# A change to a kernel

A Trainium2 kernel in raw Bass. Each change is traced through the code before it is run; then its result is given, and at the end why.

## The inputs

From the reference program:

~~~python
kernel_name = 'mk_gnn_ffn_d1_gnn_r16_15f1ed'
~~~

The reference program's inputs, by name, type and shape:

~~~text
x: float32 [3125, 256]
src: int32 [50000]
dst: int32 [50000]
L0_gnn_W: float32 [256, 2048]
L0_gnn_att_src: float32 [8, 256]
L0_gnn_att_dst: float32 [8, 256]
L0_gnn_bias: float32 [256]
L0_ffn_router_w: float32 [8, 256]
L0_ffn_w1: float32 [8, 256, 256]
L0_ffn_b1: float32 [8, 256]
L0_ffn_w2: float32 [8, 256, 256]
L0_ffn_b2: float32 [8, 256]
~~~

## The kernel

This version passes the check below. Parts that the changes do not touch are left out, as marked.

~~~python
from contextlib import ExitStack
import concourse.bass as bass
from concourse import mybir
F32 = mybir.dt.float32
I32 = mybir.dt.int32
U8 = mybir.dt.uint8
ALU = mybir.AluOpType
ACT = mybir.ActivationFunctionType
AX_X = mybir.AxisListType.X
PE, POOL = mybir.EngineType.PE, mybir.EngineType.Pool
P = 128
BIG = 1e30
# ... lines 13 to 17 left out
EXP_LOW = -87.0
LOG2E = 1.4426950408889634
ROUND = 12582912.0
EXP2_COEF = [1.53533621e-04, 1.33988746e-03, 9.61843736e-03, 5.55033247e-02, 2.40226479e-01, 6.93147203e-01]
CHUNKS = 16
BLK = 128
# ... lines 24 to 27 left out
HOME = 32
UNIT = 2
SPREAD = 20
OVER = SPREAD - UNIT
# ... lines 32 to 34 left out
TURN_BLOCKS = 4
# ... lines 36 to 46 left out
AGG_RING = 3
# ... lines 48 to 51 left out
def gat_moe_kernel(nc, x, src, dst, W, att_src, att_dst, gnn_bias, router_w, w1, b1, w2, b2, out):
# ... lines 53 to 56 left out
    TILES = -(-N // P)
    FULL = N // P
    LAST = N - FULL * P
    NB = -(-E // (BLK * 2 * QUAD)) * 2 * QUAD
    EP = NB * BLK
    TURN_ROWS = NB // TURN_BLOCKS
    RUN = TURN_BLOCKS * BLK
    TURN_LAST = E - (TURN_ROWS - 1) * RUN
    HOMES = P // HOME
    LAST_WHOLE = LAST // 16 * 16
    TURN_WHOLE = TURN_ROWS // 16 * 16
    NS = TILES * HOMES
    GB = CHUNKS * GROUP_KB
    ROOM = 2 * GB
    GROUPS = len(GROUP_PLAN)
    WHOLE = sum(kb == GROUP_KB for kb, _ in GROUP_PLAN)
# ... lines 73 to 78 left out
    PIECES = 2 * CHUNKS + 1
    assert TURN_BLOCKS * TURN_ROWS == NB and 0 < TURN_LAST <= RUN and TURN_ROWS <= P
    assert LOOK_UPS[-1][1] == TILES and H * CHUNKS == P and D == 2 * P and C == D and N < TILES * P
    assert first_of[GROUPS] == NB and LOOPED % 2 == 0 and LAST_BLOCKS % (2 * QUAD) == 0 and SLOT0 % QUAD == 0
    assert all(kb == GROUP_KB and ch == CHUNKS for kb, ch in GROUP_PLAN[:WHOLE])
    assert all(kb * ch == SHORT for kb, ch in GROUP_PLAN[WHOLE:-1]) and SHORT == SPREAD_RING * QUAD
    assert all((first_of[g] + SLOT0) % ROOM + first_of[g + 1] - first_of[g] <= ROOM for g in range(GROUPS - 2, GROUPS))
    assert SLOTS * H <= 512 and 2 * GB % (SPREAD_RING * QUAD) == 0 and TILES % UNROLL == 0 and NS % ACC_RING == 1
    BANK = 512 // (UNIT * H)
    MAX_PLACE = (ACC_RING - 1) * BANK + HOME // UNIT - 1
    assert MAX_PLACE < 128 and UNIT == 2 and BANK == 32 and NS < 128
# ... lines 90 to 102 left out
    assert FIRST_JOBS <= -(-(2 * (FIRST_TILES * P - P + LAST) - NX * (P - 1)) // P) and FIRST_TILES % UNROLL == 0 and FIRST_TILES <= TN_RING
    assert Y_RING == len(BASE_STORES) and BASE_STORES[-1][1] == TILES - UNROLL
# ... lines 105 to 107 left out
    assert N <= NOBODY
    slot_table = nc.dram_tensor("slot_table", [SLOT_ROWS + 2 * P, SLOT], F32).ap()
    MIRROR = TILES * P - 1
    with ExitStack() as ctx:
# ... lines 112 to 133 left out
        assert o <= RING
# ... lines 135 to 141 left out
        assert at_w1 + 4 * D <= at_W and at_raw0 + 2 * RAW <= at_x and at_agg0 + AGG <= RING
        assert at_x <= (first_of[WHOLE - 1] + SLOT0) % ROOM * ROW + GB * ROW
# ... lines 144 to 153 left out
        assert o <= at_x
# ... lines 155 to 162 left out
        assert o <= at_agg1
# ... lines 164 to 169 left out
        ahead_of = ring[0:1, o:o + N2 * len(FIVES) * NX].rearrange("p (j b) -> p j b", b=len(FIVES) * NX)
        o += N2 * len(FIVES) * NX
        assert o <= at_w1
        SCAN = GL + 5
        NSCAN = 11
        STAGE = HOME_COLS
        arena = sb("arena", [P, SPREAD_RING * QUAD * SPREAD * H + NSCAN * SCAN + ACC_RING * STAGE + NB * H])
        o = 0
        spread = arena[0:BLK, o:o + SPREAD_RING * QUAD * SPREAD * H].rearrange("p (q n) -> p q n", n=SPREAD * H)
        starts_in = arena[0:TURN_ROWS, o:o + RUN * H]
# ... lines 180 to 186 stand in the diff
        dst_keys = arena[0:TURN_ROWS, o:o + RUN].bitcast(I32)
        o += NSCAN * SCAN
        edges_i = arena[0:TURN_ROWS, o:o + 2 * RUN].bitcast(I32).rearrange("p (a n) -> p a n", a=2)
        edges_end = arena[TURN_ROWS // 32 * 32:TURN_ROWS, o:o + 2 * RUN].bitcast(I32)
        edges_f = arena[0:TURN_ROWS, o + 2 * RUN:o + 4 * RUN].rearrange("p (a n) -> p a n", a=2)
        assert 4 * RUN <= ACC_RING * STAGE
        stage = [arena[:, o + j * STAGE:o + (j + 1) * STAGE] for j in range(ACC_RING)]
        o += ACC_RING * STAGE
        score_d = arena[0:BLK, o:o + NB * H].rearrange("p (b h) -> p b h", h=H)
        home_f, first_f, even_f, slot_f, last_home_f, extra_f, row_f = (
# ... lines 197 to 200 left out
        assert 8 * NB <= NB * H
        assert RUN * H + 2 * NB <= SPREAD_RING * QUAD * SPREAD * H and RUN * H <= NSCAN * SCAN
# ... lines 203 to 217 left out
        assert o <= ARENA
        tT = [sb(f"tT{j}", [P, 2, P]) for j in range(2)]
        zero_rows = sb("zero_rows", [P, SLOT])
        start_rows = sb("start_rows", [TURN_ROWS, H])
        start_idx = sb("start_idx", [TURN_ROWS, 1], I32)
# ... lines 223 to 225 left out
        hot_room = sb("hot", [BLK, GB * SPREAD])
        hot = hot_room[:, :].rearrange("p (s d) -> p s d", d=SPREAD)
        same_node = hot_room[0:TURN_ROWS, 0:RUN]
# ... lines 229 to 232 left out
        ids = sb("ids", [P, HOME])
# ... lines 234 to 269 left out
        for n in (keep_cols, GL - BLK, SHORT * SPREAD, LAST_BLOCKS * SPREAD):
            spare.append(early[:, at:at + n])
            at += n
        assert at <= dead * H
        early_hot = [spare[n][0:BLK, :].rearrange("p (s d) -> p s d", d=SPREAD) for n in (2, 3)]
# ... lines 275 to 279 left out
        node_keys = sb("node_keys", [P, TILES])
        row_places = sb("row_places", [TURN_ROWS, 1], I32)
# ... lines 282 to 292 left out
        chunk_sel = sb("chunk_sel", [P, CHUNKS])
# ... lines 294 to 296 left out
        piece_in = sb("piece_in", [P, 6, CHUNKS])
# ... lines 298 to 304 left out
        piece_out = sb("piece_out", [P, 2, CHUNKS])
# ... lines 306 to 337 left out
        job_i = sb("job_i", [P, JOBS], I32)
        job_wait = sb("job_wait", [1, JOBS, CLOSE], I32)
        five_at = sb("five_at", [1, len(FIVES), NX])
        job_w = [sb(f"job_w{j}", [P, 2]) for j in range(3)]
        dest_wide = sb("dest_wide", [P, NX])
        banks = ctx.enter_context(nc.psum_tensor("banks", [P, 8, 512], F32))
        bank = [banks[:, j, :] for j in range(8)]
        xsT_bank = [bank[0], bank[3]]
        h_bank = [bank[1], bank[2]]
        y_bank = [bank[4], bank[5]]
        columns = banks[:, :, :].rearrange("p (k b) n -> p k (b n)", k=2)
# ... lines 349 to 354 stand in the diff
        in_edges, in_W, in_small = sem("in_edges"), sem("in_W"), sem("in_small")
        in_att = [sem(f"in_att{a}") for a in range(2)]
        edges_pad, keys_ready, dst_stored = sem("edges_pad"), sem("keys_ready"), sem("dst_stored")
        in_nodes = [sem(f"in_nodes{i}") for i in range(TILES // UNROLL)]
        in_proj_w, in_weights = sem("in_proj_w"), sem("in_weights")
        whole_done = sem("whole_done")
        dve_chain, pool_chain = sem("dve_chain"), sem("pool_chain")
        pool_mark = sem("pool_mark")
        consts_ready, moe_consts = sem("consts_ready"), sem("moe_consts")
        x_pad, node_pad = sem("x_pad"), sem("node_pad")
        edges_ready, edgesT_done, idx_ready = sem("edges_ready"), sem("edgesT_done"), sem("idx_ready")
# ... lines 366 to 379 left out
        filled_ready, score_dT_done, score_d_ready = sem("filled_ready"), sem("score_dT_done"), sem("score_d_ready")
# ... lines 381 to 386 left out
        alpha_scan, alphaT_done, alpha_ready, rescaled = (
            sem("alpha_scan"), sem("alphaT_done"), sem("alpha_ready"), sem("rescaled"))
# ... lines 389 to 418 left out
        def turned_bank(t):
            return bank[4 + t % 2] if t < TILES - UNROLL else bank[(7, 5)[t % 2]]
# ... lines 421 to 440 left out
        def blocks_of(g):
            return chunks_of(g) * kb_of(g)
        def got_of(g):
            return g % 2 if g < GROUPS - 2 else g - GROUPS + 4
        def got_by(g):
            return 16 * sum(blocks_of(i) for i in range(g + 1) if got_of(i) == got_of(g))
        block = ctx.enter_context(nc.Block())
        @block.sync
        def _(sp):
            for a, ends_of in ((1, dst), (0, src)):
                sp.dma_start(edges_i[0:TURN_WHOLE, a, :], ends_of[0:TURN_WHOLE * RUN].rearrange("(i n) -> i n", n=RUN))\
                    .then_inc(in_edges, 16)
            sp.wait_ge(edges_pad, 1)
            for a, ends_of in ((1, dst), (0, src)):
                for i in range(TURN_WHOLE, TURN_ROWS):
                    n = min(RUN, E - i * RUN)
                    sp.dma_start(edges_i[i:i + 1, a, 0:n], ends_of[i * RUN:i * RUN + n].rearrange("(i n) -> i n", i=1))\
# ... lines 458 to 466 left out
            sp.dma_start(starts_table[0:EP, :].rearrange("(i n) h -> i (n h)", n=RUN), starts_in)\
                .then_inc(starts_zeroed, 16)
            def load_scan(g):
# ... lines 470 to 475 left out
                line = dst_scan[g % 2]
                if g == 0:
                    sp.dma_start(line[0:H, 1:n + 2], bass.AP(tensor=dst_table.tensor, offset=0, ap=[[0, H], [1, n + 1]]))\
                        .then_inc(in_scan[g % 2], 16)
                    sp.dma_start(line[H:H * ch, 0:n + 2], bass.AP(tensor=dst_table.tensor, offset=n - 1, ap=[[n, ch - 1], [0, H], [1, n + 2]]))\
                        .then_inc(in_scan[g % 2], 16)
                elif g < GROUPS - 1:
                    sp.dma_start(line[0:H * ch, 0:n + 2], bass.AP(tensor=dst_table.tensor, offset=at - 1, ap=[[n, ch], [0, H], [1, n + 2]]))\
                        .then_inc(in_scan[g % 2], 16)
                else:
                    sp.dma_start(line[0:H * (ch - 1), 0:n + 2],
                                 bass.AP(tensor=dst_table.tensor, offset=at - 1, ap=[[n, ch - 1], [0, H], [1, n + 2]]))\
                        .then_inc(in_scan[g % 2], 16)
                    sp.dma_start(line[H * (ch - 1):H * ch, 0:n + 1], bass.AP(tensor=dst_table.tensor, offset=EP - n - 1, ap=[[0, H], [1, n + 1]]))\
# ... lines 490 to 504 left out
            sp.dma_start(starts_in, starts_table[0:EP, :].rearrange("(i n) h -> i (n h)", n=RUN))\
# ... lines 506 to 586 left out
        def _(pool):
            count = [0]
            def link(ins):
                count[0] += 1
                ins.then_inc(pool_chain, 1)
                pool.wait_ge(pool_chain, count[0])
# ... lines 593 to 599 left out
            pool.tensor_copy(ids[:, :], ids_i[:, :]).then_inc(consts_ready, 1)
            pool.wait_ge(consts_ready, 2)
            link(pool.tensor_scalar(node_keys[:, :], node_ids[:, :], -1.0, float(MIRROR), ALU.mult, ALU.add))
            link(pool.tensor_scalar(node_half[:, 0:TILES], node_keys[:, :], 0.5, None, ALU.subtract))
            pool.tensor_scalar(node_half[:, TILES:], node_keys[:, :], 0.5, None, ALU.add).then_inc(consts_ready, 1)
            link(pool.iota(row_places[:, :], pattern=[[0, 1]], base=TURN_ROWS - 1, channel_multiplier=-1))
# ... lines 606 to 615 left out
            pool.indirect_dma_start(dst_table.rearrange("(i n) -> i n", n=RUN), bass.IndirectOffsetOnAxis(row_places[:, 0:1], 0),
# ... lines 617 to 649 left out
            def far_blocks(g):
                pool.wait_ge(alpha_ready, g + 1)
                is_far = pool.value_load(far[0:1, g:g + 1], min_val=0, max_val=2 * NS)
                with pool.If(is_far > 0):
                    before_g = pool.value_load(far_before[0:1, g:g + 1], min_val=0, max_val=NB)
                    with pool.Fori(0, blocks_of(g) // 2) as s:
                        for j in range(2):
# ... lines 657 to 659 left out
                            pool.tensor_copy(far_rows[:, j, :].unsqueeze(1),
# ... lines 661 to 665 left out
                            with pool.If(more > 0):
                                with pool.Fori(0, more) as d:
# ... lines 668 to 670 left out
                                    to = pool.snap((at + d) % NS)
                                    pool.tensor_tensor(extra_rel[:, :], dst_far[:, bass.ds(b, 1)],
                                                       home_at[0:BLK, bass.ds(to, 1)], ALU.subtract)\
                                        .then_inc(extra_rel_ready, 1)
                                    pool.wait_ge(extra_rel_ready, n + 1)
                                    pool.tensor_tensor(extra_hot[:, 0, :], ids[0:BLK, :],
                                                       extra_rel[:, 0:1].to_broadcast([BLK, HOME]),
                                                       ALU.subtract).then_inc(extra_rel_ready2, 1)
# ... lines 679 to 683 left out
                                    pool.tensor_tensor(
                                        extra[:, bass.ds(n % 2, 1), :].rearrange("p o (d h) -> p o d h", h=H),
                                        extra_hot[:, :, :].unsqueeze(3).to_broadcast([BLK, 1, HOME, H]),
                                        alpha[:, bass.ds(b, 1), :].unsqueeze(2).to_broadcast([BLK, 1, HOME, H]),
# ... lines 688 to 706 left out
            for g in range(2, GROUPS - 1):
                far_blocks(g - 2)
                gather(g, 0, blocks_of(g))
# ... lines 710 to 712 left out
            gather(GROUPS - 1, now, blocks_of(GROUPS - 1))
# ... lines 714 to 785 left out
        def _(pe):
# ... lines 787 to 791 left out
            for a in (1, 0):
                for r in range(TURN_BLOCKS):
                    m = pe.transpose(bank[a][:, r * TURN_ROWS:(r + 1) * TURN_ROWS], edges_f[:, a, r * BLK:(r + 1) * BLK],
                                     ident[0:TURN_ROWS, 0:TURN_ROWS])
            m.then_inc(edgesT_done, 1)
            pe.wait_ge(dst_ready, 1)
            pe.matmul(bank[7][:, 0:NB], ones_row[0:1, :], dst_far[0:1, :], start=True, stop=True).then_inc(first_bc_done, 1)
            pe.matmul(bank[3][0:1, 0:NB], ident[:, BLK - 1:BLK], dst_far[:, :], start=True, stop=True).then_inc(last_row_done, 1)
            def turn_x(pair):
                if pair >= len(TURNED_BANKS):
                    pe.wait_ge(xT_ready, pair - len(TURNED_BANKS) + 1)
                for t in range(2 * pair, min(TILES, 2 * pair + 2)):
                    i = t // UNROLL
                    pe.wait_ge(in_x[i], 16 * (1 if i < TILES // UNROLL - 1 else 3))
                    for k in range(2):
                        at = t % 2 * D + k * P
                        m = pe.transpose(bank[TURNED_BANKS[pair % len(TURNED_BANKS)]][:, at:at + P], xn[:, t, k * P:(k + 1) * P],
                                         ident[:, :])
                m.then_inc(xT_done, 1)
            def mean_va(a):
                pe.wait_ge(va_summed, a + 1)
                for k in range(2):
                    m = pe.matmul(bank[(1, 3)[a]][:, 0:H], ones_sq[:, :], va[:, k, a * H:(a + 1) * H], start=(k == 0), stop=(k == 1))
                m.then_inc(va_mean_done, 1)
            def score(a, t):
                for k in range(2):
                    m = pe.matmul(bank[a][:, t * H:(t + 1) * H], xT[:, t, k * P:(k + 1) * P], va[:, k, a * H:(a + 1) * H],
# ... lines 819 to 840 left out
            for to, row in ((4, even_f), (5, home_f), (6, last_home_f)):
                m = pe.matmul(bank[to][:, 0:NB], ones_row[0:1, :], row[0:1, :], start=True, stop=True)
            m.then_inc(home_bc_done, 1)
            pe.wait_ge(step_cols_ready, 1)
            for c in range(2):
                m = pe.transpose(bank[2][0:1, c * P:(c + 1) * P], step_cols[:, c:c + 1], ident[:, :])
            m.then_inc(step_row_done, 1)
            for h in range(H):
                pe.wait_ge(filled_ready, h + 1)
                for r in range(TURN_BLOCKS):
                    m = pe.transpose(bank[h][:, r * TURN_ROWS:(r + 1) * TURN_ROWS], filled_in[:, h, r * BLK:(r + 1) * BLK],
                                     ident[0:TURN_ROWS, 0:TURN_ROWS])
# ... lines 853 to 855 left out
            def add_block(at, lhs, weights):
                for k in range(2):
                    m = pe.matmul(columns[:, k, bass.ds(at * (UNIT * H), SPREAD * H)], lhs[:, k * P:(k + 1) * P], weights,
                                  start=False, stop=True, skip_group_check=True)
                return m
            def turn_scores(g, kb):
                pe.wait_ge(e_ready, g + 1)
                for k in range(kb):
                    m = pe.transpose(turn_bank[:, k * BLK:(k + 1) * BLK], edge_e[:, k, :], ident[:, :])
                m.then_inc(eT_done, 1)
            def gather_pieces(g, chunks):
                pe.wait_ge(pieces_ready, g + 1)
                pe.matmul(turn_bank[0:H, JOIN_AT:JOIN_AT + 6 * CHUNKS], head_sel[0:H * chunks, :], piece_in[0:H * chunks, :, :],
# ... lines 869 to 873 left out
            def turn_alpha(g, kb, chunks):
                pe.wait_ge(alpha_scan, g + 1)
                to = alpha_bank[:, 0:chunks * kb * H].rearrange("p (c k h) -> p k c h", k=kb, h=H)
                for k in range(kb):
                    m = pe.transpose(to[:, k, :, :], buf_X[0:H * chunks, k * BLK:(k + 1) * BLK], ident[0:H * chunks, 0:H * chunks])
# ... lines 879 to 945 left out
            gather_pieces(0, CHUNKS)
            return_pieces(0)
            turn_alpha(0, GROUP_KB, CHUNKS)
# ... lines 949 to 953 left out
            for g in range(LOOPED, GROUPS):
                if g == GROUPS - 1:
                    pe.drain().then_inc(whole_done, 1)
                group(g, first_of[g] // QUAD, slot_of(first_of[g]), first_of[g] // QUAD % SPREAD_RING, blocks_of(g), min(g + 1, GROUPS - 1),
# ... lines 958 to 961 left out
            def project(t):
# ... lines 963 to 969 left out
                for k in range(2):
                    for h in range(H):
                        m = pe.matmul(bank[proj_bank(t)][:, 0:D], aggt[t % AGG_RING][:, k * H + h, :], W_sb[:, k, h * C:(h + 1) * C],
# ... lines 973 to 984 left out
            def router(s, t):
# ... lines 986 to 988 left out
                for k in range(2):
                    m = pe.matmul(bank[6][:, s * NX:(s + 1) * NX], tT[t % 2][:, k, :], router_sb[:, k, :],
                                  start=(k == 0), stop=(k == 1))
                m.then_inc(logit_done, 1)
            def positions(q):
                pe.wait_ge(taken_ready, q + 1)
                t1 = (q + 1) * UNROLL
                if t1 in (FIRST_TILES, TILES):
                    pe.matmul(bank[7][:, COUNTS], ones_sq[:, :], taken[:, t1, :], start=True, stop=True)
                pe.matmul(bank[7][:, POSITIONS], before_me[:, :], pick_tmp[:, :, :], start=True, stop=False)
                pe.matmul(bank[7][:, POSITIONS], ones_sq[:, :], taken[:, q * UNROLL:t1, :],
# ... lines 1000 to 1070 left out
        def _(act):
# ... lines 1072 to 1076 left out
            def count_blocks(n):
                if n >= 2:
                    act.wait_ge(blocks_counted, n - 1)
                act.activation(count_junk[n % 2], bank[7][:, 0:NB], ACT.Sign, bias=node_half[:, n:n + 1], scale=-1.0,
                               accum_out=counted[:, n:n + 1]).then_inc(blocks_counted, 1)
            for pair in range((TILES + 1) // 2):
# ... lines 1083 to 1086 left out
                act.copy(xT[:, t0:t1, :].rearrange("p t d -> p (t d)"),
                         bank[TURNED_BANKS[pair % len(TURNED_BANKS)]][:, 0:(t1 - t0) * D]).then_inc(xT_ready, 1)
            for n in range(TILES, 2 * TILES):
                count_blocks(n)
            for h in range(H):
                act.wait_ge(score_dT_done, h + 1)
                act.copy(score_d[:, :, h].rearrange("p (i r) -> p r i", r=TURN_BLOCKS),
                         bank[h][:, 0:NB].rearrange("p (r i) -> p r i", r=TURN_BLOCKS)[:, :, ::-1]).then_inc(score_d_ready, 1)
            act.wait_ge(score_d_ready, H)
            act.wait_ge(zeros_ready, 1)
            act.wait_ge(steps_ready, 1)
            for r in range(ACC_RING):
                act.copy(bank[r], zeros[:, 0:1].to_broadcast([P, 512]))
                act.copy(bank[r + 4], zeros[:, 0:1].to_broadcast([P, 512])).then_inc(acc_free, 1)
# ... lines 1101 to 1104 left out
            for v in range(NS):
# ... lines 1106 to 1118 left out
                act.copy(views[0], zeros[:, 0:1].to_broadcast([P, SLOTS * H]))
                act.wait_ge(drained, 2 * v + 2)
                act.copy(views[1], zeros[:, 0:1].to_broadcast([P, SLOTS * H])).then_inc(acc_free, 1)
                act.dma_start(agg_table[v], stage[j]).then_inc(stage_out[j], 16)
            act.wait_ge(in_small, 16 * 5)
            def own_part(t):
# ... lines 1125 to 1130 left out
                to = aggt[t % AGG_RING].rearrange("p (k h) (v n) -> p k h v n", k=2, n=HOME)[:, :, :, ::-1, ::-1]
                for k in range(2):
                    a = act.copy(to[:, k, :, :, OVER:HOME],
# ... lines 1134 to 1190 left out
        def _(dve):
            count = [0]
            def link(ins):
                count[0] += 1
                ins.then_inc(dve_chain, 1)
                dve.wait_ge(dve_chain, count[0])
            def inv_sqrt(chained, y, var, t, half_v):
                chained(dve.tensor_scalar(half_v, var, LN_EPS, None, ALU.add))
                chained(dve.tensor_single_scalar(t.bitcast(I32), half_v.bitcast(I32), 1, op=ALU.arith_shift_right))
                chained(dve.tensor_scalar(y.bitcast(I32), t.bitcast(I32), -1.0, RSQRT_MAGIC, ALU.mult, ALU.add))
                chained(dve.tensor_scalar(half_v, half_v, -0.5, None, ALU.mult))
                for _ in range(NEWTON_STEPS):
# ... lines 1203 to 1212 stand in the diff
                    link(dve.scalar_tensor_tensor(q, q, c, r, ALU.add, ALU.mult))
                link(dve.scalar_tensor_tensor(to, q, 1.0, u, ALU.add, ALU.mult))
            dve.memset(edges_end, N).then_inc(edges_pad, 1)
            dve.memset(zeros[:, :], 0.0).then_inc(zeros_ready, 1)
            link(dve.memset(ones_row[:, :], 1.0))
            dve.memset(starts_in, 0.0).then_inc(zero_ready, 1)
            dve.wait_ge(in_edges, 16 * 2 * (1 + TURN_ROWS - TURN_WHOLE))
            link(dve.tensor_scalar(edges_f[:, 1, :], edges_i[:, 1, ::-1], -1.0, float(MIRROR), ALU.mult, ALU.add))
            dve.tensor_copy(edges_f[:, 0, :], edges_i[:, 0, ::-1]).then_inc(edges_ready, 1)
            dve.tensor_copy(dst_keys, edges_f[:, 1, :]).then_inc(keys_ready, 1)
            dve.wait_ge(edgesT_done, 1)
            dve.tensor_copy(dst_far[:, :].rearrange("p (i r) -> p r i", r=TURN_BLOCKS),
                            bank[1][:, 0:NB].rearrange("p (r i) -> p r i", r=TURN_BLOCKS)[:, :, ::-1]).then_inc(dst_ready, 1)
            dve.tensor_copy(idx[:, :].rearrange("p (i r) -> p r i", r=TURN_BLOCKS),
                            bank[0][:, 0:NB].rearrange("p (r i) -> p r i", r=TURN_BLOCKS)[:, :, ::-1]).then_inc(idx_ready, 1)
# ... lines 1228 to 1235 left out
            def center_va(a):
                dve.wait_ge(va_mean_done, a + 1)
                some = va[:, :, a * H:(a + 1) * H]
                dve.scalar_tensor_tensor(some, bank[(1, 3)[a]][:, 0:H].unsqueeze(1).to_broadcast([P, 2, H]), -1.0 / D, some,
                                         ALU.mult, ALU.add).then_inc(va_ready, 1)
            def scale_scores(a):
                dve.wait_ge(score_done, a + 1)
                dve.tensor_tensor(score_all[:, :, a * H:(a + 1) * H], bank[a][:, 0:TILES * H].rearrange("p (t h) -> p t h", h=H),
                                  rstd[:, :].unsqueeze(2).to_broadcast([P, TILES, H]), ALU.mult).then_inc(score_ready, 1)
# ... lines 1245 to 1248 left out
            link(dve.tensor_copy(start_idx[:, :], edges_i[:, 1, RUN - 1:RUN]))
            dve.wait_ge(edges_ready, 1)
            link(dve.memset(same_node[:, 0:1], 0.0))
            link(dve.tensor_tensor(same_node[:, 1:RUN], edges_f[:, 1, 1:RUN], edges_f[:, 1, 0:RUN - 1], ALU.is_equal))
# ... lines 1253 to 1256 left out
            link(dve.tensor_copy(last_i[:, :], bank[3][0:1, 0:NB]))
# ... lines 1258 to 1266 left out
            link(dve.tensor_tensor(half[:, :], stats[:, :, 1], stats[:, :, 4], ALU.subtract))
# ... lines 1268 to 1272 left out
            for t in range(TILES):
                if t % 2 == 0:
                    dve.wait_ge(xT_done, t // 2 + 1)
                dve.tensor_scalar(xn[:, t, :], xn[:, t, :], mean[:, t:t + 1], rstd[:, t:t + 1],
                                  ALU.subtract, ALU.mult).then_inc(xn_ready, 1)
# ... lines 1278 to 1296 left out
            link(dve.tensor_single_scalar(row_tmp[:, :], last_i[:, :], 5, op=ALU.arith_shift_right))
            link(dve.tensor_copy(last_home_f[:, :], row_tmp[:, :]))
            link(dve.tensor_single_scalar(row_tmp[:, :], first_i[:, :], -UNIT, op=ALU.bitwise_and))
            link(dve.tensor_copy(even_f[:, :], row_tmp[:, :]))
            link(dve.tensor_copy(extra_f[:, :], last_i[:, :]))
            link(dve.tensor_tensor(extra_f[:, :], extra_f[:, :], even_f[:, :], ALU.subtract))
            link(dve.tensor_scalar(extra_f[:, :], extra_f[:, :], float(SPREAD), None, ALU.is_ge))
            link(dve.tensor_tensor(last_home_f[:, :], last_home_f[:, :], home_f[:, :], ALU.subtract))
            link(dve.scalar_tensor_tensor(extra_f[:, :], last_home_f[:, :], 1.0, extra_f[:, :], ALU.add, ALU.mult))
            link(dve.scalar_tensor_tensor(last_home_f[:, :], extra_f[:, :], -1.0, home_f[:, :], ALU.add, ALU.add))
            dve.sem_inc(home_row_ready, 1)
# ... lines 1308 to 1318 stand in the diff
            link(dve.scalar_tensor_tensor(inside[:, 0, :], block_of[:, :], float(BLK), inside[:, 0, :], ALU.mult, ALU.add))
            link(dve.tensor_copy(starts_at[:, :], inside[:, 0, :]))
            link(dve.tensor_single_scalar(starts_at[:, :], starts_at[:, :], 9, op=ALU.arith_shift_right))
            link(dve.tensor_copy(block_of[:, :], starts_at[:, :]))
            link(dve.scalar_tensor_tensor(inside[:, 0, :], block_of[:, :], -2.0 * RUN, inside[:, 0, :], ALU.mult, ALU.add))
            link(dve.tensor_scalar(inside[:, 0, :], inside[:, 0, :], float((TURN_ROWS - 1) * RUN), None, ALU.add))
            link(dve.tensor_tensor(inside[:, 0, :], inside[:, 0, :], trash_at[:, :], ALU.subtract))
            link(dve.tensor_tensor(inside[:, 0, :], inside[:, 0, :], inside[:, 1, :], ALU.mult))
            link(dve.tensor_tensor(inside[:, 0, :], inside[:, 0, :], trash_at[:, :], ALU.add))
            dve.tensor_copy(starts_at[:, :], inside[:, 0, :]).then_inc(starts_ready, 1)
            scale_scores(1)
            link(dve.tensor_copy(extras[:, :], extra_f[:, :]))
            link(dve.memset(extra_sum[:, 0:1], 0.0))
            link(dve.tensor_tensor_scan(extra_sum[:, 1:NB], extra_f[:, 0:NB - 1], extra_f[:, 0:NB - 1], 0.0, ALU.add, ALU.bypass))
            link(dve.tensor_copy(extra_before[:, :], extra_sum[:, :]))
            homes_q = home_f[:, :].rearrange("p (g b) -> p g b", b=QUAD)
            link(dve.tensor_tensor(span_f[:, :], homes_q[:, :, QUAD - 1], homes_q[:, :, 0], ALU.subtract))
# ... lines 1336 to 1344 left out
            for g0, g1 in alike:
                link(dve.tensor_scalar(far_f[:, 1, g0:g1], far_f[:, 0, g0:g1], float(blocks_of(g0)), None, ALU.mult))
            link(dve.memset(far_sum[:, 0:1], 0.0))
            link(dve.tensor_tensor_scan(far_sum[:, 1:GROUPS + 1], far_f[:, 1, :], far_f[:, 1, :], 0.0, ALU.add, ALU.bypass))
# ... lines 1349 to 1352 left out
            for to, row in ((b_home, home_f), (b_slot, slot_f), (b_first, first_f)):
                for some, of in at_bounds:
                    link(dve.tensor_copy(to[:, some], row[:, of]))
# ... lines 1356 to 1361 left out
            link(dve.tensor_scalar(b_tmp, b_tmp, 1.0, 512.0, ALU.subtract, ALU.mult))
# ... lines 1363 to 1365 left out
            link(dve.tensor_tensor(b_over, b_over, b_tmp, ALU.subtract))
# ... lines 1367 to 1380 left out
            link(dve.scalar_tensor_tensor(dst_rel[:, :], bank[4][0:BLK, 0:NB], -1.0, dst_far[:, :], ALU.mult, ALU.add))
            link(dve.tensor_scalar(reach_junk[0:BLK, :], dst_rel[:, :], float(SPREAD), None, ALU.is_ge))
            link(dve.scalar_tensor_tensor(dst_far[:, :], dst_far[:, :], 1.0, reach_junk[0:BLK, :], ALU.add, ALU.mult))
            link(dve.tensor_scalar(dst_far[:, :], dst_far[:, :], 1.0, None, ALU.subtract))
            home_ids = node_ids[:, 0:1]
            link(dve.tensor_copy(first_home_bc, bank[5][:, 0:NB]))
            link(dve.tensor_copy(last_home_bc, bank[6][:, 0:NB]))
            link(dve.tensor_scalar(reach_junk, first_home_bc, home_ids, None, ALU.is_le))
            link(dve.tensor_reduce(step_cols[:, 0:1], reach_junk, AX_X, ALU.add))
            link(dve.scalar_tensor_tensor(reach_junk, last_home_bc, home_ids, first_home_bc, ALU.min, ALU.subtract))
# ... lines 1391 to 1396 left out
            link(dve.tensor_copy(marks_f[:, :], bank[2][0:1, 0:NS]))
            link(dve.scalar_tensor_tensor(marks_f[:, :], bank[2][0:1, P:P + NS], 1024.0, marks_f[:, :], ALU.mult, ALU.add))
            link(dve.scalar_tensor_tensor(marks_f[:, :], need_f[:, 0, :], 2.0 ** 20, marks_f[:, :], ALU.mult, ALU.add))
            dve.tensor_copy(marks_to[:, :], marks_f[:, :]).then_inc(steps_ready, 1)
            link(dve.tensor_reduce(chunk_sel[:, :], ident[:, :].rearrange("p (c h) -> p c h", h=H), AX_X, ALU.add))
            link(dve.tensor_reduce(head_sel[:, :], ident[:, :].rearrange("p (c h) -> p h c", h=H), AX_X, ALU.add))
            link(dve.tensor_copy(head_selT[:, :].rearrange("p (c h) -> p c h", h=H),
                                 ident[0:H, 0:H].unsqueeze(1).to_broadcast([H, CHUNKS, H])))
            link(dve.memset(ones8[:, :], 1.0))
            link(dve.memset(piece_m[:, 0:1], -BIG))
            link(dve.memset(piece_s[:, 0:1], 0.0))
            link(dve.memset(piece_link[:, :], 0.0))
            dve.wait_ge(starts_in_sem, 16)
            dve.wait_ge(start_rows_in, 16)
# ... lines 1411 to 1417 stand in the diff
                j = g - (GROUPS - 2)
                if j >= 0:
                    return early_keep[j], early_first[j], early_last[j], early_hot[j], ends_of[j + 1], inner_of[j + 1]
                return keep, first_mask, last_mask, hot, ends_of[0], inner_of[0]
            def flags(g):
                keep, first_mask, last_mask, hot, ends, inner = masks(g)
                kb = kb_of(g)
                n = kb * BLK
                line = dst_scan[g % 2]
                dve.wait_ge(in_scan[g % 2], 16 * (2 if g == 0 else g // 2 + 1 + (g % 2 == 0) + (g == GROUPS - 1)))
                dve.tensor_tensor(keep[:, 0:n + 1], line[:, 0:n + 1], line[:, 1:n + 2], ALU.is_equal).then_inc(scan_read, 1)
# ... lines 1429 to 1442 stand in the diff
                kb, nb = kb_of(g), blocks_of(g)
                slot, b = slot_of(first_of[g]), first_of[g]
                dve.wait_ge(got[got_of(g)], got_by(g))
                here = min(nb, ROOM - slot)
                link(dve.tensor_tensor(edge_z[:, 0:here, :], rows[:, slot:slot + here, D:ROW], score_d[:, b:b + here, :], ALU.add))
                if here < nb:
                    link(dve.tensor_tensor(edge_z[:, here:nb, :], rows[:, 0:nb - here, D:ROW], score_d[:, b + here:b + nb, :],
                                           ALU.add))
                z = edge_z[:, 0:nb, :].rearrange("p (c k) h -> p k c h", k=kb)
                for k in range(kb):
                    link(dve.scalar_tensor_tensor(edge_e[:, k, 0:H * chunks_of(g)].rearrange("p (c h) -> p c h", h=H), z[:, k, :, :], NEG_SLOPE,
                                                  z[:, k, :, :], ALU.mult, ALU.max))
                dve.sem_inc(e_ready, 1)
            def local_softmax(g):
# ... lines 1457 to 1472 stand in the diff
                dve.tensor_tensor(piece_in[:, :, :], chunk_sel[:, :].unsqueeze(1).to_broadcast([P, 6, CHUNKS]),
                                  ends[:, :].unsqueeze(2).to_broadcast([P, 6, CHUNKS]), ALU.mult).then_inc(pieces_ready, 1)
                link(dve.tensor_scalar(M, M, SOFTMAX_EPS, None, ALU.add))
# ... lines 1476 to 1485 stand in the diff
                link(dve.tensor_copy(piece_all[:, :, 1:PIECES].rearrange("p q (c n) -> p q n c", n=2), pairs))
                link(dve.tensor_scalar(piece_reset[:, :], piece_link[:, :], 1.0, BIG, ALU.subtract, ALU.mult))
                F, X, U, V, R, Q = (b[:, :] for b in (piece_f, piece_x, piece_u, piece_n, piece_r, piece_q))
                M, S = piece_m[:, :], piece_s[:, :]
                back = piece_reset[:, 1:PIECES + 1][:, ::-1]
                link(dve.tensor_tensor_scan(F, piece_reset[:, 0:PIECES], M, -BIG, ALU.add, ALU.max))
# ... lines 1492 to 1498 stand in the diff
                link(dve.tensor_copy(S[:, 0:1], V[:, PIECES - 1:PIECES]))
                link(dve.tensor_scalar(V, V, SOFTMAX_EPS, None, ALU.add))
                link(dve.reciprocal(V, V))
                link(dve.tensor_tensor(F, X, V, ALU.mult))
                dve.tensor_scalar(fac_diag[:, :], ident[0:H, 0:H], piece_f[:, 0:1], None, ALU.mult).then_inc(fac_ready, 1)
            def weigh(g):
                keep, first_mask, last_mask, hot, ends, inner = masks(g)
                n = kb_of(g) * BLK
                X, T = buf_X[:, 0:n], buf_R[:, 0:n]
                dve.wait_ge(fac_done, g + 1)
                got_back = alpha_bank[:, FACTORS_AT + 1:FACTORS_AT + PIECES].rearrange("p (c n) -> p n c", n=2)
                link(dve.tensor_tensor(piece_out[:, :, :], got_back, chunk_sel[:, :].unsqueeze(1).to_broadcast([P, 2, CHUNKS]),
                                       ALU.mult))
                link(dve.tensor_copy(old_scale[:, :], alpha_bank[:, OLD_AT:OLD_AT + H]))
                link(dve.tensor_reduce(scale_ends[:, :], piece_out[:, :, :], AX_X, ALU.add))
                link(dve.tensor_scalar(scale_ends[:, :], scale_ends[:, :], 1.0, None, ALU.subtract))
# ... lines 1515 to 1521 stand in the diff
                            for row in (bound_main, bound_over)]
            def rescale(g, at, cols):
                if g > 0:
                    dve.wait_ge(block_done, first_of[g] + 1)
                    if g == GROUPS - 1:
                        dve.wait_ge(whole_done, 1)
                    dve.wait_ge(acc_free, at + 1)
                    for col in cols:
                        for k in range(2):
                            sums = columns[:, k, bass.ds(col, H)]
# ... lines 1532 to 1535 left out
            def spreads(g):
                keep, first_mask, last_mask, hot, ends, inner = masks(g)
                for q in range(blocks_of(g) // QUAD):
                    quad = first_of[g] // QUAD + q
                    if quad >= SPREAD_RING:
                        dve.wait_ge(block_done, (quad - SPREAD_RING + 1) * QUAD + 1)
                    s = quad % SPREAD_RING * QUAD
                    dve.tensor_tensor(
                        spread[:, s:s + QUAD, :].rearrange("p s (d h) -> p s d h", h=H),
                        hot[:, q * QUAD:(q + 1) * QUAD, :].unsqueeze(3).to_broadcast([BLK, QUAD, SPREAD, H]),
                        alphas_in_bank(g)[:, q * QUAD:(q + 1) * QUAD, :].unsqueeze(2).to_broadcast([BLK, QUAD, SPREAD, H]),
                        ALU.mult).then_inc(spread_ready, 1)
                    if q == 0:
                        keep_alpha(g)
            for g in range(GROUPS):
                if g < GROUPS - 2:
                    flags(g)
                if g == GROUPS - 3:
                    flags(GROUPS - 2)
                    flags(GROUPS - 1)
                if g == 0:
                    dve.wait_ge(score_d_ready, H)
                scores(g)
                local_softmax(g)
                join_pieces(g)
                at, cols = bound(g) if g else (0, ())
                divide(g)
                weigh(g)
                rescale(g, at, cols)
                dve.wait_ge(alphaT_done, g + 1)
                spreads(g)
            def over_part(t):
# ... lines 1568 to 1576 left out
                to = aggt[t % AGG_RING].rearrange("p (k h) (v n) -> p k h v n", k=2, n=HOME)[:, :, :, ::-1, ::-1]
                if t < EARLY:
                    for k in range(2):
                        dve.tensor_copy(to[:, k, :, :, OVER:HOME],
                                        raw[j][:, :, k, OVER:HOME, :].rearrange("p v n h -> p h v n"))
                for k in range(2):
                    if t:
                        dve.tensor_tensor(to[:, k, :, 0, 0:OVER], raw[j][:, 0, k, 0:OVER, :].rearrange("p n h -> p h n"),
                                          raw[(t - 1) % RAW_RING][:, HOMES - 1, k, HOME:SLOTS, :].rearrange("p n h -> p h n"),
                                          ALU.add)
                    else:
                        dve.tensor_copy(to[:, k, :, 0, 0:OVER], raw[j][:, 0, k, 0:OVER, :].rearrange("p n h -> p h n"))
                    a = dve.tensor_tensor(to[:, k, :, 1:HOMES, 0:OVER],
# ... lines 1590 to 1592 left out
            def bc(v, tiles):
                return v.unsqueeze(2).to_broadcast([P, tiles, NX])
            def add_node(t):
                dve.wait_ge(bias_added, t + 1)
                dve.wait_ge(proj_done, t + 1)
                dve.scalar_tensor_tensor(x_all[:, rows_of(t), :], bank[proj_bank(t)][:, 0:D], 1.0 / H, x_all[:, rows_of(t), :], ALU.mult, ALU.add)\
# ... lines 1599 to 1601 left out
            def normalise(t0, tiles):
# ... lines 1603 to 1605 left out
                link(dve.tensor_tensor(half[:, a], stats[:, a, 1], stats[:, a, 4], ALU.subtract))
# ... lines 1607 to 1611 left out
                for s in range(tiles):
# ... lines 1613 to 1616 left out
                    dve.tensor_scalar(tn[t % TN_RING][:, 0:D], x_all[:, rows_of(t), :], mean[:, t:t + 1], rstd[:, t:t + 1],
                                      ALU.subtract, ALU.mult).then_inc(tn_ready, 1)
            def parts(q):
                tiles = slice(q * UNROLL, (q + 1) * UNROLL)
                r = [row5[:, n, :] for n in range(8)]
                return tiles, r, rev_ids[:, :].unsqueeze(1).to_broadcast([P, UNROLL, NX])
            def shift_logits(q):
                tiles, r, rev = parts(q)
                dve.wait_ge(logit_done, tiles.stop)
                scores = bank[6][:, 0:UNROLL * NX].rearrange("p (s e) -> p s e", e=NX)
                link(dve.tensor_reduce(r[0], scores, AX_X, ALU.max))
                dve.tensor_tensor(logits[:, :, :], scores, bc(r[0], UNROLL), ALU.subtract).then_inc(shift_ready, 1)
# ... lines 1629 to 1658 left out
            def pick_weights(q):
# ... lines 1660 to 1664 left out
                link(dve.tensor_tensor(r[2], r[2], r[3], ALU.subtract))
                link(dve.tensor_tensor(tags[:, tiles, 2], r[2], r[5], ALU.mult))
            def places_in_lists(q):
                tiles, r, rev = parts(q)
                dve.wait_ge(pos_done, q + 1)
                link(dve.tensor_tensor(probs[:, :, :], bank[7][:, POSITIONS].rearrange("p (s e) -> p s e", e=NX),
                                       slot_base[:, :].unsqueeze(1).to_broadcast([P, UNROLL, NX]), ALU.add))
# ... lines 1672 to 1681 left out
            def count_jobs(n):
                if n == 0:
                    dve.wait_ge(pos_done, FIRST_TILES // UNROLL)
                    link(dve.tensor_copy(counts_i[:, :], bank[7][:, COUNTS]))
                else:
                    dve.wait_ge(pos_done, TILES // UNROLL)
                    link(dve.tensor_copy(counts[:, :], bank[7][:, COUNTS]))
# ... lines 1689 to 1695 left out
                if n:
                    link(dve.tensor_tensor(dest_wide[:, :], dest_wide[:, :], first_lists[:, :], ALU.subtract))
                link(dve.tensor_tensor_scan(list_ends[:, :], dest_wide[:, :], dest_wide[:, :], 0.0, ALU.add, ALU.bypass))
                if n == 0:
                    link(dve.tensor_scalar(dest_wide[:, :], list_ends[:, :], float(FIRST_JOBS), None, ALU.min))
                    link(dve.tensor_copy(first_lists[:, 0:1], dest_wide[:, 0:1]))
                    link(dve.tensor_tensor(first_lists[:, 1:], dest_wide[:, 1:], dest_wide[:, 0:NX - 1], ALU.subtract))
# ... lines 1703 to 1707 left out
            def job_lists(n):
                cols, room, wide, ids_of, (lists, at, tmp) = job_parts(n)
                ends_of = list_ends[:, :].unsqueeze(1).to_broadcast(wide)
                link(dve.tensor_tensor(room, ids_of.unsqueeze(2).to_broadcast(wide), ends_of, ALU.is_ge))
# ... lines 1712 to 1714 left out
                link(dve.tensor_tensor(at, ids_of, at, ALU.subtract))
                link(dve.tensor_scalar(job_rev[:, cols], lists, -1.0, float(NX), ALU.mult, ALU.add))
            def job_rows(n):
                cols, room, wide, ids_of, (lists, at, tmp) = job_parts(n)
                if n:
                    link(dve.tensor_tensor(room, job_rev[:, cols].unsqueeze(2).to_broadcast(wide),
                                           rev_ids[:, :].unsqueeze(1).to_broadcast(wide), ALU.is_equal))
                    link(dve.tensor_tensor(room, room, first_lists[:, :].unsqueeze(1).to_broadcast(wide), ALU.mult))
# ... lines 1723 to 1733 left out
            def first_waits():
# ... lines 1735 to 1737 left out
                dve.tensor_scalar(job_wait[:, cols, :], tmp[0:1, :].unsqueeze(2).to_broadcast([1, FIRST_JOBS, CLOSE]), 16.0, None,
                                  ALU.mult).then_inc(job_waits_ready, 1)
            def compare_rows(last):
# ... lines 1741 to 1745 left out
                link(dve.tensor_tensor(ahead_of, row_at.unsqueeze(2).to_broadcast(wide),
                                       five_at[:, :, :].rearrange("p q e -> p (q e)").unsqueeze(1).to_broadcast(wide), ALU.is_ge))
            def count_fives(to):
                lists = job_tmp[0:1, 0, FIRST_JOBS:]
                link(dve.tensor_reduce(to, ahead_of, AX_X, ALU.add))
                link(dve.scalar_tensor_tensor(to, lists, -float(len(FIVES)), to, ALU.mult, ALU.add))
# ... lines 1752 to 1881 left out
~~~

## The check

Each version is built for the chip and then run in the instruction-level simulator with its race detector on. The run must end, and the outputs must be finite and agree with the reference within bounds. A version can fail by a data race, a semaphore race, a deadlock, NaN or inf, wrong values, a read of memory that it has not written, or a refusal by the build. The simulator fills memory that was never written with NaN and refuses most reads of bytes that still belong to an earlier tile. The race detector takes semaphore waits and drains, with what follows from them, as order. Queue order serves between TensorE's matmuls and transposes, except in the row-tile case below; on another engine it does not order a compute instruction's write after an earlier compute instruction's read, whatever the distance. It also counts as data races, when nothing orders them, two engines on one PSUM bank and 32-partition quadrant, reads included; two matmuls from different row tiles of one tiling mode into one bank and quadrant; and two Pool instructions in which different Q7 cores both read or both write the same 16 partitions, the cores being counted from each operand's start partition. A wait on an engine's compute instruction covers its earlier compute instructions. Most reads of SBUF or PSUM bytes last written under another tensor's name are refused, padding included.

## Change 1, to the kernel above

~~~diff
--- before.py
+++ after.py
@@ -180,7 +180,7 @@
         is_before = arena[:, o:o + TILES * BLK].rearrange("p (t j) -> p t j", j=BLK)
         first_i, last_i = (arena[0:1, o + RUN * H + n * NB:o + RUN * H + (n + 1) * NB].bitcast(I32) for n in range(2))
         o += SPREAD_RING * QUAD * SPREAD * H
-        keep, reset, first_mask, last_mask, buf_F, buf_M, buf_X, buf_U, buf_N, buf_R, buf_Q = (
+        keep, reset, first_mask, last_mask, buf_F, buf_M, buf_X, buf_U, buf_N, buf_R, _ = (
             arena[:, o + n * SCAN:o + (n + 1) * SCAN] for n in range(NSCAN))
         filled_in = arena[0:TURN_ROWS, o:o + RUN * H].rearrange("p (h n) -> p h n", h=H)
         node_block = arena[:, o:o + TILES * BLK].bitcast(I32).rearrange("p (t j) -> p t j", j=BLK)
@@ -349,6 +349,10 @@
         turn_bank, alpha_bank = bank[3], bank[7]
         JOIN_AT, FACTORS_AT, OLD_AT = GL, GL, GL + 64
         assert JOIN_AT + 6 * CHUNKS <= 512 and FACTORS_AT + PIECES <= OLD_AT and OLD_AT + H <= 512
+        ids_row = bank[3][:, 480:480 + SPREAD]
+        keys_row = bank[3][:, 448:448 + TILES]
+        same_row = bank[7][0:TURN_ROWS, 0:RUN]
+        assert JOIN_AT + 6 * CHUNKS <= 480 and NB <= 448 and 448 + TILES <= 480
         def alphas_in_bank(g):
             return alpha_bank[:, 0:blocks_of(g) * H].rearrange("p (b h) -> p b h", h=H)
         in_x = [sem(f"in_x{i}") for i in range(TILES // UNROLL)]
@@ -1203,10 +1207,10 @@
                     chained(dve.tensor_tensor(t, y, y, ALU.mult))
                     chained(dve.tensor_tensor(t, t, half_v, ALU.mult))
                     chained(dve.scalar_tensor_tensor(y, t, 1.5, y, ALU.add, ALU.mult))
-            def exp(to, x, u, n, r, q):
-                link(dve.tensor_scalar(r, x, LOG2E, EXP_LOW * LOG2E, ALU.mult, ALU.max))
-                link(dve.tensor_scalar(n, r, ROUND, ROUND, ALU.add, ALU.subtract))
-                link(dve.tensor_tensor(r, r, n, ALU.subtract))
+            def exp(to, x, scaled, u, n, r, q):
+                link(dve.tensor_scalar(scaled, x, LOG2E, EXP_LOW * LOG2E, ALU.mult, ALU.max))
+                link(dve.tensor_scalar(n, scaled, ROUND, ROUND, ALU.add, ALU.subtract))
+                link(dve.tensor_tensor(r, scaled, n, ALU.subtract))
                 link(dve.tensor_scalar(u.bitcast(I32), n, 127.0, 2.0 ** 23, ALU.add, ALU.mult))
                 link(dve.tensor_scalar(q, r, EXP2_COEF[0], None, ALU.mult))
                 for c in EXP2_COEF[1:]:
@@ -1308,11 +1312,14 @@
             dve.wait_ge(node_block_in, 16 * TILES)
             dve.wait_ge(starts_zeroed, 16)
             dve.wait_ge(consts_ready, 5)
-            node_bc = node_keys[:, :].unsqueeze(2).to_broadcast([P, TILES, BLK])
+            link(dve.tensor_copy(keys_row, node_keys[:, :]))
+            link(dve.tensor_copy(ids_row, ids[:, 0:SPREAD]))
+            node_bc = keys_row.unsqueeze(2).to_broadcast([P, TILES, BLK])
             for n, op in enumerate((ALU.is_lt, ALU.is_le)):
                 link(dve.tensor_tensor(is_before, node_block, node_bc, op))
                 link(dve.tensor_reduce(inside[:, n, :], is_before, AX_X, ALU.add))
             dve.wait_ge(blocks_counted, 2 * TILES)
+            link(dve.tensor_copy(same_row, same_node))
             link(dve.tensor_tensor(inside[:, 1, :], inside[:, 1, :], counted[:, TILES:], ALU.add))
             link(dve.tensor_tensor(inside[:, 1, :], inside[:, 1, :], counted[:, 0:TILES], ALU.subtract))
             link(dve.tensor_tensor(inside[:, 1, :], inside[:, 1, :], inside[:, 0, :], ALU.is_gt))
@@ -1411,7 +1418,7 @@
             link(dve.tensor_copy(starts_in[:, 0:H], start_rows[:, :]))
             values = starts_in.rearrange("p (n h) -> p h n", h=H)
             for h in range(H):
-                dve.tensor_tensor_scan(filled_in[:, h, :], same_node, values[:, h, :], 0.0, ALU.mult, ALU.add)\
+                dve.tensor_tensor_scan(filled_in[:, h, :], same_row, values[:, h, :], 0.0, ALU.mult, ALU.add)\
                     .then_inc(filled_ready, 1)
             dve.wait_ge(score_dT_done, H)
             def masks(g):
@@ -1429,14 +1436,14 @@
                 dve.wait_ge(scan_read, g + 1)
                 link(dve.memset(first_mask[:, 0:1], 1.0))
                 link(dve.memset(last_mask[:, n - 1:n], 1.0))
-                link(dve.tensor_tensor_scan(first_mask[:, 1:n], keep[:, 1:n], keep[:, 1:n], 1.0, ALU.mult, ALU.bypass))
-                link(dve.tensor_tensor_scan(last_mask[:, 0:n - 1][:, ::-1], keep[:, 1:n][:, ::-1], keep[:, 1:n][:, ::-1], 1.0,
-                                            ALU.mult, ALU.bypass))
+                unread = ids_row[:, 0:1].to_broadcast([P, n - 1])
+                link(dve.tensor_tensor_scan(first_mask[:, 1:n], keep[:, 1:n], unread, 1.0, ALU.mult, ALU.bypass))
+                link(dve.tensor_tensor_scan(last_mask[:, 0:n - 1][:, ::-1], keep[:, 1:n][:, ::-1], unread, 1.0, ALU.mult, ALU.bypass))
                 link(dve.tensor_copy(ends[:, 4:5], keep[:, 0:1]))
                 link(dve.tensor_copy(ends[:, 5:6], first_mask[:, n - 1:n]))
                 link(dve.tensor_scalar(inner[:, :], ends[:, 5:6], -1.0, 1.0, ALU.mult, ALU.add))
                 link(dve.tensor_tensor(hot[:, 0:blocks_of(g), :],
-                                       ids[0:BLK, 0:SPREAD].unsqueeze(1).to_broadcast([BLK, blocks_of(g), SPREAD]),
+                                       ids_row.unsqueeze(1).to_broadcast([BLK, blocks_of(g), SPREAD]),
                                        dst_rel[:, first_of[g]:first_of[g + 1]].unsqueeze(2)
                                        .to_broadcast([BLK, blocks_of(g), SPREAD]), ALU.is_equal))
             def scores(g):
@@ -1457,16 +1464,16 @@
                 keep, first_mask, last_mask, hot, ends, inner = masks(g)
                 n = kb_of(g) * BLK
                 link(dve.tensor_scalar(reset[:, 0:n + 1], keep[:, 0:n + 1], 1.0, BIG, ALU.subtract, ALU.mult))
-                F, M, X, U, V, R, Q = (b[:, 0:n] for b in (buf_F, buf_M, buf_X, buf_U, buf_N, buf_R, buf_Q))
+                F, M, U, V, R = (b[:, 0:n] for b in (buf_F, buf_M, buf_U, buf_N, buf_R))
                 both = slice(0, n, n - 1)
                 dve.wait_ge(eT_done, g + 1)
                 line = turn_bank[:, 0:n]
                 link(dve.tensor_tensor_scan(F, reset[:, 0:n], line, -BIG, ALU.add, ALU.max))
                 link(dve.tensor_tensor_scan(M[:, ::-1], reset[:, 1:n + 1][:, ::-1], F[:, ::-1], -BIG, ALU.add, ALU.max))
-                link(dve.tensor_tensor(X, line, M, ALU.subtract))
+                link(dve.tensor_tensor(line, line, M, ALU.subtract))
                 link(dve.tensor_copy(ends[:, 0:2], M[:, both]))
-                exp(X, X, U, V, R, Q)
-                link(dve.tensor_tensor_scan(F, keep[:, 0:n], X, 0.0, ALU.mult, ALU.add))
+                exp(line, line, line, U, V, R, line)
+                link(dve.tensor_tensor_scan(F, keep[:, 0:n], line, 0.0, ALU.mult, ALU.add))
                 link(dve.tensor_tensor_scan(M[:, ::-1], reset[:, 1:n + 1][:, ::-1], F[:, ::-1], -BIG, ALU.add, ALU.max))
                 link(dve.tensor_copy(ends[:, 2:4], M[:, both]))
                 link(dve.tensor_tensor(ends[:, 3:4], ends[:, 3:4], inner[:, :], ALU.mult))
@@ -1476,10 +1483,10 @@
                 link(dve.reciprocal(M[:, 0:BLK], M[:, 0:BLK]))
             def divide(g):
                 n = kb_of(g) * BLK
-                X, M = buf_X[:, 0:n], buf_M[:, 0:n]
+                line, M = turn_bank[:, 0:n], buf_M[:, 0:n]
                 if n > BLK:
                     link(dve.reciprocal(M[:, BLK:n], M[:, BLK:n]))
-                link(dve.tensor_tensor(X, X, M, ALU.mult))
+                link(dve.tensor_tensor(line, line, M, ALU.mult))
             def join_pieces(g):
                 dve.wait_ge(pieces_done, g + 1)
                 pairs = turn_bank[0:H, JOIN_AT:JOIN_AT + 6 * CHUNKS].rearrange("p (q n c) -> p q n c", q=3, n=2)
@@ -1492,7 +1499,7 @@
                 link(dve.tensor_tensor_scan(V[:, ::-1], back, F[:, ::-1], -BIG, ALU.add, ALU.max))
                 link(dve.tensor_tensor(X, M, V, ALU.subtract))
                 link(dve.tensor_copy(M[:, 0:1], V[:, PIECES - 1:PIECES]))
-                exp(X, X, U, V, R, Q)
+                exp(X, X, R, U, V, R, Q)
                 link(dve.tensor_tensor(X, X, S, ALU.mult))
                 link(dve.tensor_tensor_scan(F, piece_link[:, 0:PIECES], X, 0.0, ALU.mult, ALU.add))
                 link(dve.tensor_tensor_scan(V[:, ::-1], back, F[:, ::-1], -BIG, ALU.add, ALU.max))
@@ -1515,7 +1522,7 @@
                 link(dve.tensor_tensor(scale_ends[:, 1:2], scale_ends[:, 1:2], inner[:, :], ALU.mult))
                 link(dve.tensor_scalar(T, first_mask[:, 0:n], scale_ends[:, 0:1], 1.0, ALU.mult, ALU.add))
                 link(dve.scalar_tensor_tensor(T, last_mask[:, 0:n], scale_ends[:, 1:2], T, ALU.mult, ALU.add))
-                dve.tensor_tensor(X, X, T, ALU.mult).then_inc(alpha_scan, 1)
+                dve.tensor_tensor(X, turn_bank[:, 0:n], T, ALU.mult).then_inc(alpha_scan, 1)
             def bound(g):
                 at = dve.value_load(bound_home[0:1, g - 1:g], min_val=0, max_val=NS - 1)
                 return at, [dve.value_load(row[0:1, g - 1:g], min_val=0, max_val=ACC_RING * 512 - H)
~~~

### Trace

1. The diff, hunk by hunk.
- Line 180: `buf_Q` loses its name; the arena layout is unchanged.
- Line 349: new PSUM views `ids_row` (bank 3, columns 480..499), `keys_row` (bank 3, from column 448), `same_row` (bank 7, columns 0..RUN).
- `exp` gains the argument `scaled`.
- Line 1312: the DVE copies `node_keys` and `ids` into bank 3; `node_bc` reads PSUM; `same_node` is copied into bank 7 after `blocks_counted`.
- Line 1418: the fill scans read `same_row`.
- `flags`: the scans take `unread` from `ids_row`; `hot` reads `ids_row`.
- `local_softmax`, `divide`, `weigh`: the work moves from `buf_X` into `turn_bank` (bank 3) in place.
- `join_pieces`: `exp(X, X, R, U, V, R, Q)`.

2. Operand legality. RUN = 4 × 128 = 512, so `same_row` is one whole bank. All new PSUM writes are fp32 from the DVE. The Trainium skill, page "PSUM — Partial Sum Buffer", allows a VectorE instruction one PSUM tensor input at most. Each changed instruction has at most one: `node_bc`, `same_row`, `unread`, `ids_row` or `line`. In `exp(line, line, line, U, V, R, line)` the names map to u=U, n=V, r=R, q=line, so `scalar_tensor_tensor(q, q, c, r, ...)` and the last one with `u` also read PSUM once. `hot` has BLK = 128 = P partitions, matching `ids_row`. Nothing here is illegal.

3. Values in `exp`. `scaled` is last read in `tensor_tensor(r, scaled, n, ALU.subtract)`, and `q` (the same `line`) is first written two links later. Every step is a `link`. In `join_pieces`, scaled = R reproduces the old code. The arithmetic is unchanged.

4. Are the first writes into bank 3 ordered after its earlier users? TensorE wrote `bank[3][0:1, 0:NB]`, read by the DVE at `link(dve.tensor_copy(last_i[:, :], bank[3][0:1, 0:NB]))`, and `bank[3][:, 0:H]` in `mean_va(1)`. `turn_x` uses `TURNED_BANKS`, whose value is left out, and ScalarE reads those banks, raising `xT_ready`. The DVE waits on `xT_done` for every pair before line 1278, which covers the TensorE writes of `turn_x`. The order against ScalarE's last `xT` copy depends on lines that are left out; no finding is drawn from it.

5. `same_row`. ScalarE reads `bank[7][:, 0:NB]` in `count_blocks`; the copy stands behind `dve.wait_ge(blocks_counted, 2 * TILES)`, which covers all of them. The copy is linked, and the scans come later. H × CHUNKS = P gives H = 8, so the fill transposes use `bank[h]` for h = 0..7, bank 7 included. The transposes into `bank[7]` stand behind `pe.wait_ge(filled_ready, h + 1)` = 8, the completion of the last scan that reads `same_row`. That wait closes the hazard on bank 7.

6. Does `ids_row` survive until `flags`? The same loop writes
`bank[h][:, r * TURN_ROWS:(r + 1) * TURN_ROWS]` for r = 0..3, that is columns 0..NB−1. For h = 3 the new assert NB <= 448 keeps this clear of columns 480..499. Cleared written-bits do not alter data, and the DVE only reads the bytes. TensorE leaves `ids_row` intact. These transposes follow `filled_ready` ≥ 4, long after the two copies, so they are ordered with them.

7. ScalarE on bank 3, the score copy. For h = 3, `act.copy(score_d[:, :, h]..., bank[h][:, 0:NB]...)` follows `act.wait_ge(score_dT_done, h + 1)` = 4. On the DVE, the last wait before the group loop is `dve.wait_ge(score_dT_done, H)`, a TensorE semaphore. The loop for g = 0 reads:
`if g < GROUPS - 2: flags(g)`, and only afterwards `if g == 0: dve.wait_ge(score_d_ready, H)`.
So `flags(0)` runs before the DVE has waited on any ScalarE copy. That `flags(0)` is in this branch needs GROUPS > 2; TensorE's `turn_alpha(0, ...)` before `range(LOOPED, GROUPS)` and the early masks for the last two groups fit that. If GROUPS were 2, no `flags` would run at all.

8. What does `flags(0)` wait on? `in_scan[0]` ≥ 32 (DMAs from the SP queue) and `scan_read` ≥ 1 (its own instruction), then `dve_chain` links. Before the change it touched SBUF only. Now two scans read `ids_row[:, 0:1]` and the `hot` compare reads `ids_row`, all on bank 3, partitions 0..127. ScalarE's copy for h = 3 reads bank 3 on partitions 0..127 too. The same PSUM page states that two engines on one bank and quadrant collide even when both read and the columns are disjoint, and the check counts that as a data race.

9. Can the two be ordered indirectly? DVE after ScalarE would need a wait that follows from `score_d_ready` ≥ 4. The waits in front of `load_scan(0)` on the SP queue are left out; the loads read `dst_table`, and `dst_scan` is not among the printed arena views. The printed code keeps a separate `score_d_ready` wait after `flags(0)`. ScalarE after DVE is impossible: the copy waits only on `score_dT_done` ≥ 4, raised from `filled_ready`, which precedes `flags(0)`. On the printed lines nothing orders the ScalarE read of bank 3 with the DVE reads in `flags(0)`.

10. The zeroing loop. After `score_d_ready` ≥ 8, `zeros_ready` and `steps_ready`, ScalarE writes `bank[r]` and `bank[r + 4]` for r < ACC_RING. ACC_RING is left out; `turn_bank` = bank 3 and `alpha_bank` = bank 7 sit outside the accumulators only for ACC_RING ≤ 3, which leaves banks 0..2 and 4..6. `ids_row` is then not zeroed.

11. Bank 3 inside the group loop. TensorE writes it in `turn_scores(g)` after `e_ready` ≥ g+1 and in `gather_pieces(g)` after `pieces_ready` ≥ g+1.
- `flags(g)` is linked and precedes `dve.sem_inc(e_ready, 1)` of `scores(g)`; `gather_pieces(g−1)` was awaited through `pieces_done`. This holds for g = 1, a middle g and g = GROUPS−3, where three `flags` calls precede `scores`.
- After `pieces_ready` the DVE touches only `buf_M` until `dve.wait_ge(pieces_done, g + 1)`; `divide(g)` comes after `join_pieces(g)`, so its write of `line` is ordered.
- `weigh(g)` reads `turn_bank[:, 0:n]` and raises `alpha_scan`; `dve.wait_ge(alphaT_done, g + 1)` follows from it and precedes `e_ready` for g+1, so `turn_scores(g + 1)` is ordered after the read.
- `buf_X` is now written only in `weigh(g)`, after `alphaT_done` ≥ g covered the previous transposes.
- JOIN_AT = GL and JOIN_AT + 96 <= 480 keep the pieces off `ids_row`. Whether the `first_mm` of `gather_pieces` is set is left out; it clears bits only.

12. Partitions beyond H × chunks. `turn_scores` transposes the full `edge_e[:, k, :]`, so all 128 partitions of `line` are written as before, and the values reaching `buf_X` equal the old ones.

13. Weighing. Operands are legal, values agree with the old path, and bank 7 and the group loop are closed by named waits. The fault is steps 7 to 9: DVE reads of `ids_row` in `flags(0)` against ScalarE's read of `bank[3][:, 0:NB]`, with `score_d_ready` awaited one call too late. The detector judges by missing order, so it holds on every schedule, unless an unprinted SP wait ties `in_scan[0]` to ScalarE's progress. The open question of step 4 would be of the same kind. The forecast is a PSUM bank conflict reported as a data race.

Verdict before the run: it fails with a data race (chance of passing: 17 in 100).

### Result

The version failed with a data race.

~~~text
PsumBankConflict: PSUM bank conflict (core 0): DVE READ(banks) and the earlier Activation READ(banks) both use PSUM bank 3, partitions 0-31, and nothing orders them: the earlier instruction is Activation instruction #70 and engine DVE is only synchronized with Activation instructions through #66.
Prior Instruction I-19156 : ACT TensorCopy wait:S[score_dT_done]>=4 out=[dt.float32@arena_set+11802:[[14935, 128], [8, 4], [32, 98]]] in=[dt.float32@banks_set+1633:[[4096, 128], [98, 4], [-1, 98]]]  update:S[score_d_ready]++1
Current Instruction I-24907 : DVE TensorScalarPtr wait:S[dve_chain]>=215 out=[dt.float32@arena_set+5899:[[14935, 128], [1, 383]]] in=[dt.float32@arena_set+5121:[[14935, 128], [1, 383]], 1, dt.float32@banks_set+2016:[[4096, 128], [0, 383]]] op0=AluOpType.mult reverse0=False op1=AluOpType.bypass reverse1=False apply_transpose=False is_tensor_scalar_addr=False is_scalar_tensor_tensor=True is_tensor_tensor_scan=True negate_second_output=False  update:S[dve_chain]++1
~~~

## Trying a fix

Steps 7 to 9 found it. ACT I-19156 is the h = 3 score copy in bank 3; DVE I-24907 is the `first_mask` scan of `flags(0)`, reading `unread` there. A repair must await `score_d_ready` before `flags(0)`; that wait also covers the `hot` compare.

~~~diff
--- before.py
+++ after.py
@@ -1422,4 +1422,5 @@
                     .then_inc(filled_ready, 1)
             dve.wait_ge(score_dT_done, H)
+            dve.wait_ge(score_d_ready, H)
             def masks(g):
                 j = g - (GROUPS - 2)
@@ -1561,6 +1562,4 @@
                     flags(GROUPS - 2)
                     flags(GROUPS - 1)
-                if g == 0:
-                    dve.wait_ge(score_d_ready, H)
                 scores(g)
                 local_softmax(g)
~~~

All H ScalarE score copies now precede every DVE access to bank 3 in the group loop. They need only `score_dT_done`, fed by scans issued before the moved wait, so no deadlock cycle appears. The copies of `ids_row` and `keys_row` already passed the detector. The remaining risk is a later conflict on bank 3 or 7 in left-out TensorE or ScalarE lines; the printed waits of the group loop make that less likely. Chance of passing: 84 in 100.

The patched version passed the check.

The run confirms the cause: with `score_d_ready` ≥ H awaited before `flags(0)`, the check passes (the patched version was not run on a chip). The patch cures the fault but adds more order than needed. Bank 3 needs only the first four increments, so `flags(0)` loses its overlap with the copies for h = 4 to 7. "A repair must await `score_d_ready` before `flags(0)`" is too strict: `flags(0)` touches only SBUF before the `first_mask` scan, so a wait for the first four increments just before that scan would order every bank 3 read in it (this was not run). "They need only `score_dT_done`" is too narrow: the copies also stand behind earlier ScalarE instructions, such as `count_blocks` with its `blocks_counted` waits. The kept `score_dT_done` wait is now redundant.

## Why change 1 failed

The rule comes from the Trainium skill, page "PSUM — Partial Sum Buffer": two engines may not use one bank and quadrant at once, even when both read and the columns are disjoint. Before the change `flags` read SBUF alone, and the wait for ScalarE's copies stood before the first read of `turn_bank`. On a chip (not run), an overlap in time would raise `PSUM_COLLISION` and could give either reader wrong data.

The trace in hindsight. Steps 7 to 9 decided it, and they hold.

Step 9 rested on left-out SP waits; the message settles that none ties `in_scan[0]` to that copy. Steps 4, 10 and 11 rested on the left-out `TURNED_BANKS`, `ACC_RING` and the flags of `gather_pieces`. The patched version keeps those accesses, and the simulator's check finds no race or wrong value there. The copy's 4 × 98 = 392 columns agree with step 6's bound of 448.

To carry over. When an operand moves from SBUF into spare columns of a PSUM bank, list every other engine's access to that bank, reads included. For each one in the same 32-partition quadrants, check that waits or drains, with what follows from them, order it before or after every new access that could meet it. A wait that stands after a new access does not order another engine's earlier access before that new access.
